# Rotary cross-retention with residual, followed by a ternary-weight gated feed-forward network

A Trainium2 kernel in raw Bass, and a series of changes to it. Each change is traced through the code, then its result is given.

The kernel walks 64 tiles of 128 rows in one software pipeline: each step works on the feed-forward part of tile s and on the retention part of tile n = s + 6, with early steps -7 to -1, a runtime loop of eight-step bodies and a tail. The sync engine queues loads and stores, GpSimd computes the rotations and the inverse deviations, the scalar engine copies PSUM and applies Silu, the vector engine does statistics, masks and quantisation, and the tensor engine does the matmuls and transposes. During the early steps the three weight matrices are loaded in four parts each, summed, rounded to ternary values and narrowed to bf16, with `ffn` and `stage_up` as staging space. The eight PSUM banks are shared among several uses. Counting semaphores order the engines against each other, and each wait names the count that it needs.

## The inputs

The reference program's inputs, by name, type and shape:

~~~text
x: float32 [16, 512, 512]
ctx_1024: float32 [16, 512, 512]
L0_ffn_w_gate: float32 [2048, 512]
L0_ffn_w_up: float32 [2048, 512]
L0_ffn_w_down: float32 [512, 2048]
~~~

## The kernel

This version passes the check below.

~~~python
import concourse.bass as bass
from concourse import mybir
from contextlib import ExitStack
import numpy as np
B, S, H = 16, 512, 512
INNER = 2048
P = 128
CH = S // P
NT = B * CH
HEADS, HD = 16, 32
GR = H // P
HPG = P // HD
NC = INNER // 512
KB = INNER // P
EPS = 1e-5
QMAX = 127.0
MAGIC = 12582912.0
LAG = 6
WPARTS = 4
BODY = 8
class Tile:
    def __init__(self, i, k):
        self.i, self.k = i, k
    def __add__(self, d):
        return Tile(self.i, self.k + d)
    def __sub__(self, d):
        return Tile(self.i, self.k - d)
    def exists(self):
        return self.i is not None or 0 <= self.k < NT
    def chunk(self):
        return self.k % CH
    def of(self, per_body, here):
        return here if self.i is None else self.i * per_body + here
    def times(self, a, b):
        return self.of(BODY * a, a * self.k + b)
    def uses(self, ring, each):
        return self.of(BODY // ring * each, each * (self.k // ring))
    def states(self, b):
        return self.of((CH - 1) * BODY // CH, (CH - 1) * (self.k // CH) + b)
FIRST = 3
LOOPS = (NT - 1 - LAG - 1 - FIRST + 1) // BODY
def wait(eng, sem, value):
    if isinstance(value, int) and value <= 0:
        return
    eng.wait_ge(sem, value)
def steps(eng, one, end=NT + 1):
    for s in range(-LAG - 1, FIRST):
        one(Tile(None, s))
    with eng.Fori(0, LOOPS) as i:
        for u in range(FIRST, FIRST + BODY):
            one(Tile(i, u))
    for s in range(FIRST + BODY * LOOPS, end):
        one(Tile(None, s))
def retention_bitffn_kernel(nc, x, ctx_in, w_gate_t, w_up_t, w_down_t, tables, causal, out):
    fp32, bf16 = mybir.dt.float32, mybir.dt.bfloat16
    ALU, ACT, AX = mybir.AluOpType, mybir.ActivationFunctionType, mybir.AxisListType
    ctx = ExitStack()
    with ctx:
        def sb(name, shape, dt=fp32):
            return ctx.enter_context(nc.sbuf_tensor(name, shape, dt))
        def sem(name):
            return ctx.enter_context(nc.semaphore(name))
        tab = sb("tab", [P, 4, CH, H])
        QCOS, QSIN, KCOS, KSIN = range(4)
        causal_sb = sb("causal_sb", [P, 512])
        ident = sb("ident", [P, P])
        identb = sb("identb", [P, P], bf16)
        ones = sb("ones", [P, P])
        neghalf = sb("neghalf", [P, 1])
        eps = sb("eps", [P, 1])
        wgu = sb("wgu", [P, 2, GR, INNER], bf16)
        wg, wu = wgu[:, 0], wgu[:, 1]
        ffn = sb("ffn", [P, 4 * INNER])
        stage_up = sb("stage_up", [P, 4 * INNER])
        wd = stage_up[:, 0:2 * INNER].bitcast(bf16).rearrange("p (k n) -> p k n", k=KB)
        wsum = sb("wsum", [P, 3 * WPARTS])
        wtot = sb("wtot", [P, 3])
        wmean = sb("wmean", [P, 3])
        winv = sb("winv", [P, 3])
        wdq = sb("wdq", [P, 3])
        x_sb = sb("x_sb", [P, 4, H])
        c_sb = sb("c_sb", [P, 4, H])
        xn = sb("xn", [P, H])
        qr = sb("qr", [P, H])
        kr = sb("kr", [P, 2, H])
        qtmp = sb("qtmp", [P, H])
        ktmp = sb("ktmp", [P, H])
        qT = sb("qT", [P, 2, H])
        kT = sb("kT", [P, 2, H])
        sm = sb("sm", [P, HPG, 512])
        st = sb("st", [P, GR, P])
        oT = sb("oT", [P, H])
        x2 = sb("x2", [P, 8, H])
        xn2 = sb("xn2", [P, H])
        xq = sb("xq", [P, H], bf16)
        xqT = sb("xqT", [P, 8, GR, P], bf16)
        bn1 = sb("bn1", [P, 6])
        mv1 = sb("mv1", [P, 2, 2])
        ve1 = sb("ve1", [P, 1])
        rstd1 = sb("rstd1", [P, 2])
        bn2 = sb("bn2", [P, 6])
        mv2 = sb("mv2", [P, 2, 2])
        ve2 = sb("ve2", [P, 1])
        rstd2 = sb("rstd2", [P, 2])
        amax = sb("amax", [P, 1])
        amaxc = sb("amaxc", [P, 8])
        ainv = sb("ainv", [P, 1])
        aqs = sb("aqs", [P, 1])
        sg = sb("sg", [P, 4])
        su = sb("su", [P, 4])
        pr = ffn[:, 0:4096].rearrange("p (b n) -> p b n", b=2)
        yb = ffn[:, 4096:5120].rearrange("p (b n) -> p b n", b=2)
        gs = ffn[:, 5120:6144].rearrange("p (b n) -> p b n", b=2)
        hq = ffn[:, 6144:7168].bitcast(bf16)
        hqT = ffn[:, 7168:8192].bitcast(bf16).rearrange("p (k n) -> p k n", k=KB)
        pm = sb("pm", [P, NC])
        pmax = sb("pmax", [P, 1])
        hm = sb("hm", [P, 1])
        hinv = sb("hinv", [P, 1])
        hqs = sb("hqs", [P, 1])
        so = sb("so", [P, 4])
        bank = [ctx.enter_context(nc.psum_tensor(f"bank{n}", [P, 512], fp32)) for n in range(8)]
        GATE_BANK, UP_BANK = [0, 2, 1, 0], [1, 0, 2, 1]
        xqT_ps = bank[2][:, 0:256].bitcast(bf16)
        dn_ps = bank[3]
        sc_ps = bank[4:8]
        oN_ps = bank[6]
        st_ps, oT_ps = bank[4], bank[5]
        hT_ps = bank[7][:, :].bitcast(bf16)
        x_loaded = [sem(f"x_loaded{n}") for n in range(4)]
        c_loaded = [sem(f"c_loaded{n}") for n in range(4)]
        ktab_loaded = [sem(f"ktab_loaded{n}") for n in range(CH)]
        qtab_loaded = [sem(f"qtab_loaded{n}") for n in range(CH)]
        causal_loaded = sem("causal_loaded")
        w_loaded = [[sem(f"w_loaded{n}_{q}") for q in range(WPARTS)] for n in range(3)]
        out_stored = [sem(f"out_stored{n}") for n in range(2)]
        consts_set = sem("consts_set")
        w_summed = sem("w_summed")
        w_total = sem("w_total")
        w_small = sem("w_small")
        w_rounded = sem("w_rounded")
        w_narrowed = sem("w_narrowed")
        w_ready = sem("w_ready")
        bn1_done, mv1_done = sem("bn1_done"), sem("mv1_done")
        ve1_done, rstd1_done = sem("ve1_done"), sem("rstd1_done")
        xn_done = sem("xn_done")
        k_products, k_rotated = sem("k_products"), sem("k_rotated")
        q_products, q_rotated = sem("q_products"), sem("q_rotated")
        q_transposed, k_transposed = sem("q_transposed"), sem("k_transposed")
        qT_copied, kT_copied = sem("qT_copied"), sem("kT_copied")
        scores_done, masked = sem("scores_done"), sem("masked")
        state_product, state_updated, state_zeroed = sem("state_product"), sem("state_updated"), sem("state_zeroed")
        attn_done, attn_copied, attn_natural = sem("attn_done"), sem("attn_copied"), sem("attn_natural")
        x2_done, bn2_done, mv2_done = sem("x2_done"), sem("bn2_done"), sem("mv2_done")
        ve2_done, rstd2_done = sem("ve2_done"), sem("rstd2_done")
        xn2_done, amax_done, amaxc_done = sem("xn2_done"), sem("amax_done"), sem("amaxc_done")
        ainv_done, aqs_done, x_rounded = sem("ainv_done"), sem("aqs_done"), sem("x_rounded")
        gu_scales = sem("gu_scales")
        xq_done, xq_transposed, xqT_copied = sem("xq_done"), sem("xq_transposed"), sem("xqT_copied")
        gate_done, up_done = sem("gate_done"), sem("up_done")
        silu_done, prod_done, pm_done = sem("silu_done"), sem("prod_done"), sem("pm_done")
        pmax_done, hm_done, hinv_done, hqs_done = sem("pmax_done"), sem("hm_done"), sem("hinv_done"), sem("hqs_done")
        h_rounded, hq_done = sem("h_rounded"), sem("hq_done")
        h_transposed, hqT_copied = sem("h_transposed"), sem("hqT_copied")
        down_done, y_done = sem("down_done"), sem("y_done")
        x_tiles = x.rearrange("b (c p) h -> (b c) p h", p=P)
        c_tiles = ctx_in.rearrange("b (c p) h -> (b c) p h", p=P)
        out_tiles = out.rearrange("b (c p) h -> (b c) p h", p=P)
        flat = "p k n -> p (k n)"
        GATE, UP, DOWN = range(3)
        weights = [(w_gate_t.rearrange("(k p) n -> p k n", p=P), ffn[:, :], wg.rearrange(flat)),
                   (w_up_t.rearrange("(k p) n -> p k n", p=P), stage_up[:, :], wu.rearrange(flat)),
                   (w_down_t.rearrange("(k p) n -> p k n", p=P), ffn[:, :], wd.rearrange(flat))]
        WCOL = 4 * INNER // WPARTS
        SUM, ROUND = range(2)
        PREPARE = [[(SUM, GATE, 0), (SUM, GATE, 1), (SUM, GATE, 2), (SUM, GATE, 3)],
                   [(SUM, UP, 0), (SUM, UP, 1), (ROUND, GATE, 0), (ROUND, GATE, 1)],
                   [(SUM, UP, 2), (SUM, UP, 3), (ROUND, GATE, 2), (ROUND, GATE, 3)],
                   [(SUM, DOWN, 0), (SUM, DOWN, 1), (ROUND, UP, 0), (ROUND, UP, 1)],
                   [(SUM, DOWN, 2), (SUM, DOWN, 3), (ROUND, UP, 2), (ROUND, UP, 3)],
                   [(ROUND, DOWN, 0), (ROUND, DOWN, 1), (ROUND, DOWN, 2), (ROUND, DOWN, 3)]]
        assert len(PREPARE) == LAG
        def early(s):
            return s.i is None and s.k < 0
        def preparation(s, q):
            return PREPARE[s.k + LAG][q] if early(s) and s.k >= -LAG else (None, None, None)
        def scaling(s):
            return (s.k + LAG) // 2 if early(s) and (s.k + LAG) % 2 == 1 and s.k >= -LAG else None
        def qk_banks(n):
            return (bank[1], bank[3]) if n.i is None and n.k <= LAG else (bank[4], bank[5])
        block = ctx.enter_context(nc.Block())
        @block.sync
        def _(sp):
            def load_x(n):
                wait(sp, x2_done, n.times(1, -3))
                sp.dma_start(x_sb[:, n.k % 4, :], x_tiles[n.times(1, 0)]).then_inc(x_loaded[n.k % 4], 16)
            def load_ctx(n):
                wait(sp, attn_done, n.times(1, -3))
                sp.dma_start(c_sb[:, n.k % 4, :], c_tiles[n.times(1, 0)]).then_inc(c_loaded[n.k % 4], 16)
            def load_tables(c, first, loaded):
                sp.dma_start(tab[:, first:first + 2, c, :],
                             tables[first:first + 2, P * c:P * (c + 1), :].rearrange("t p h -> p t h"))\
                  .then_inc(loaded[c], 16)
            def load_weight(m):
                src, stage, _ = weights[m]
                k, n = src.shape[1:]
                for q in range(WPARTS):
                    if m == DOWN:
                        sp.wait_ge(w_narrowed, GATE * WPARTS + q + 1)
                    sp.dma_start(stage[:, q * WCOL:(q + 1) * WCOL].rearrange("p (k n) -> p k n", n=n),
                                 src[:, q * k // WPARTS:(q + 1) * k // WPARTS, :]).then_inc(w_loaded[m][q], 16)
            def step(s):
                n, t = s + LAG + 1, s - 2
                if n.exists():
                    load_ctx(n)
                    if s.i is None and n.k < CH:
                        load_tables(n.k, KCOS, ktab_loaded)
                    load_x(n)
                    if s.i is None and n.k < CH:
                        load_tables(n.k, QCOS, qtab_loaded)
                if s.i is None and n.k == 0:
                    sp.dma_start(causal_sb[:, :], causal).then_inc(causal_loaded, 16)
                if s.i is None and n.k == 1:
                    load_weight(GATE)
                if s.i is None and n.k == 2:
                    load_weight(UP)
                if s.i is None and n.k == 4:
                    load_weight(DOWN)
                if t.exists():
                    wait(sp, y_done, t.times(1, 1))
                    sp.dma_start(out_tiles[t.times(1, 0)], yb[:, t.k % 2, :]).then_inc(out_stored[t.k % 2], 16)
            steps(sp, step, NT + 2)
            for slot in range(2):
                sp.wait_ge(out_stored[slot], 16 * NT // 2)
        @block.gpsimd
        def _(pool):
            g = nc.gpsimd
            g.memset(ident[:, :], 0.0).then_inc(consts_set, 1)
            g.memset(ones[:, :], 1.0).then_inc(consts_set, 1)
            g.memset(neghalf[:, :], -0.5).then_inc(consts_set, 1)
            g.memset(eps[:, :], EPS).then_inc(consts_set, 1)
            g.memset(st[:, :, :], 0.0).then_inc(consts_set, 1)
            pool.wait_ge(consts_set, 5)
            g.affine_select(out=ident[:, :], in_=ident[:, :], compare_op=ALU.not_equal, fill=1.0, base=0,
                            pattern=[[-1, P]], channel_multiplier=1).then_inc(consts_set, 1)
            pool.wait_ge(consts_set, 6)
            g.tensor_copy(identb[:, :], ident[:, :]).then_inc(consts_set, 1)
            def rstd(n, mv_done, mv, ve, ve_done, r, r_done):
                slot = n.k % 2
                wait(pool, mv_done, n.times(1, 1))
                g.tensor_tensor(ve[:, :], mv[:, slot, 1:2], eps[:, :], ALU.add).then_inc(ve_done, 1)
                wait(pool, ve_done, n.times(1, 1))
                g.tensor_tensor(r[:, slot:slot + 1], ve[:, :], neghalf[:, :], ALU.pow).then_inc(r_done, 1)
            def rotate(n, src, dst, tmp, cos, sin, products, rotated):
                pairs = lambda a: a.rearrange("p (i two) -> p i two", two=2)
                c = n.chunk()
                g.tensor_tensor(dst, src, tab[:, cos, c, :], ALU.mult).then_inc(products, 1)
                g.tensor_tensor(pairs(tmp), pairs(src)[:, :, ::-1], pairs(tab[:, sin, c, :]),
                                ALU.mult).then_inc(products, 1)
                wait(pool, products, n.times(2, 2))
                g.tensor_tensor(dst, dst, tmp, ALU.add).then_inc(rotated, 1)
            def rotate_k(n):
                slot = n.k % 4
                wait(pool, c_loaded[slot], n.uses(4, 16) + 16)
                wait(pool, attn_done, n.times(1, -1))
                if n.i is None and n.k < CH:
                    pool.wait_ge(ktab_loaded[n.k], 16)
                rotate(n, c_sb[:, slot, :], kr[:, n.k % 2, :], ktmp[:, :], KCOS, KSIN, k_products, k_rotated)
            def rotate_q(n):
                wait(pool, xn_done, n.times(1, 1))
                wait(pool, q_transposed, n.times(1, 0))
                if n.i is None and n.k < CH:
                    pool.wait_ge(qtab_loaded[n.k], 16)
                rotate(n, xn[:, :], qr[:, :], qtmp[:, :], QCOS, QSIN, q_products, q_rotated)
            def step(s):
                n = s + LAG
                if (n + 1).exists():
                    rotate_k(n + 1)
                if (n - 1).exists():
                    rstd(n - 1, mv2_done, mv2, ve2, ve2_done, rstd2, rstd2_done)
                if (n + 1).exists():
                    rotate_q(n + 1)
                if (n + 2).exists():
                    rstd(n + 2, mv1_done, mv1, ve1, ve1_done, rstd1, rstd1_done)
            rstd(Tile(None, 0), mv1_done, mv1, ve1, ve1_done, rstd1, rstd1_done)
            steps(pool, step)
        @block.scalar
        def _(act):
            a = nc.scalar
            def copy_qk(n):
                q_ps, k_ps = qk_banks(n)
                wait(act, q_transposed, n.times(1, 1))
                wait(act, attn_done, n.times(1, -1))
                a.activation(qT[:, n.k % 2, :], q_ps[:, :], ACT.Copy).then_inc(qT_copied, 1)
                wait(act, k_transposed, n.times(1, 1))
                a.activation(kT[:, n.k % 2, :], k_ps[:, :], ACT.Copy).then_inc(kT_copied, 1)
            def copy_attn(n):
                wait(act, attn_done, n.times(1, 1))
                wait(act, attn_natural, n.times(1, 0))
                a.activation(oT[:, :], oT_ps[:, :], ACT.Copy).then_inc(attn_copied, 1)
            def convert_x(n):
                wait(act, x_rounded, n.times(1, 1))
                wait(act, xq_transposed, n.times(1, 0))
                a.activation(xq[:, :], xn2[:, :], ACT.Copy, bias=-MAGIC).then_inc(xq_done, 1)
            def copy_xqT(n):
                wait(act, xq_transposed, n.times(1, 1))
                wait(act, up_done, n.times(4, -28))
                a.activation(xqT[:, n.k % 8, :, :].rearrange("p k n -> p (k n)"), xqT_ps,
                             ACT.Copy).then_inc(xqT_copied, 1)
            def silu(t, c):
                wait(act, gate_done, t.times(4, c + 1))
                if c == 0:
                    wait(act, gu_scales, t.times(2, 2))
                wait(act, prod_done, t.times(4, c - 1))
                a.activation(gs[:, c % 2, :], bank[GATE_BANK[c]][:, :], ACT.Silu,
                             scale=sg[:, t.k % 4:t.k % 4 + 1]).then_inc(silu_done, 1)
            def convert_h(t, half):
                wait(act, h_rounded, t.times(2, half + 1))
                wait(act, h_transposed, t.times(2, half - 1))
                a.activation(hq[:, 1024 * half:1024 * (half + 1)],
                             pr[:, t.k % 2, 1024 * half:1024 * (half + 1)], ACT.Copy,
                             bias=-MAGIC).then_inc(hq_done, 1)
            def copy_hT(t, half):
                wait(act, h_transposed, t.times(2, half + 1))
                wait(act, down_done, t.times(1, 0))
                a.activation(hqT[:, 8 * half:8 * (half + 1), :].rearrange("p k n -> p (k n)"), hT_ps,
                             ACT.Copy).then_inc(hqT_copied, 1)
            def prepare_weight(s, q):
                what, m, q = preparation(s, q)
                if m is None:
                    return
                _, stage, dst = weights[m]
                cols = slice(q * WCOL, (q + 1) * WCOL)
                if what == SUM:
                    act.wait_ge(w_loaded[m][q], 16)
                    wait(act, w_summed, m * WPARTS + q)
                    a.activation(x2[:, 6:8, :].rearrange("p b n -> p (b n)").bitcast(bf16), stage[:, cols], ACT.Abs,
                                 accum_out=wsum[:, m * WPARTS + q:m * WPARTS + q + 1]).then_inc(w_summed, 1)
                else:
                    act.wait_ge(w_small, 4 * m + 4)
                    a.activation(stage[:, cols], stage[:, cols], ACT.Copy, scale=winv[:, m:m + 1],
                                 bias=MAGIC).then_inc(w_rounded, 1)
            def early_step(s):
                n = s + LAG
                prepare_weight(s, 0)
                prepare_weight(s, 1)
                if (n - 1).exists():
                    convert_x(n - 1)
                    copy_xqT(n - 1)
                copy_qk(n + 1)
                prepare_weight(s, 2)
                if n.exists():
                    copy_attn(n)
                prepare_weight(s, 3)
            def step(s):
                if early(s):
                    return early_step(s)
                n = s + LAG
                if s.exists():
                    silu(s, 0)
                if n.exists() and not early(s - 1):
                    copy_qk(n)
                if (s - 1).exists():
                    copy_hT(s - 1, 0)
                if s.exists():
                    silu(s, 1)
                if (s - 1).exists():
                    copy_hT(s - 1, 1)
                if s.exists():
                    silu(s, 2)
                if (n - 1).exists():
                    convert_x(n - 1)
                if s.exists():
                    silu(s, 3)
                if (n - 1).exists():
                    copy_xqT(n - 1)
                if s.exists():
                    convert_h(s, 0)
                if n.exists():
                    copy_attn(n)
                if s.exists():
                    convert_h(s, 1)
            steps(act, step)
        @block.vector
        def _(dve):
            v = nc.vector
            def ln1_stats(n):
                slot = n.k % 4
                wait(dve, x_loaded[slot], n.uses(4, 16) + 16)
                v.bn_stats(bn1[:, :], x_sb[:, slot, :]).then_inc(bn1_done, 1)
            def ln1_wait(n):
                wait(dve, bn1_done, n.times(1, 1))
            def ln1_aggregate(n):
                v.bn_aggr(mv1[:, n.k % 2, :], bn1[:, :]).then_inc(mv1_done, 1)
            def ln1_apply(n):
                m = n.k % 2
                wait(dve, rstd1_done, n.times(1, 1))
                wait(dve, q_rotated, n.times(1, 0))
                v.tensor_scalar(xn[:, :], x_sb[:, n.k % 4, :], mv1[:, m, 0:1], rstd1[:, m:m + 1],
                                ALU.subtract, ALU.mult).then_inc(xn_done, 1)
            def mask_scores(n):
                if n.i is None and n.k == 0:
                    dve.wait_ge(causal_loaded, 16)
                wait(dve, scores_done, n.times(1, 1))
                wait(dve, attn_done, n.times(1, 0))
                for j in range(HPG):
                    v.tensor_tensor(sm[:, j, :], sc_ps[j][:, :], causal_sb[:, :], ALU.mult).then_inc(masked, 1)
            def update_state(n):
                c = n.chunk()
                if c == CH - 1:
                    return
                wait(dve, state_product, n.states(c + 1))
                wait(dve, attn_done, n.times(1, 1))
                for j in range(HPG):
                    r = slice(HD * j, HD * (j + 1))
                    new = st_ps[r, :].rearrange("p (g n) -> p g n", g=GR)[:, :, r]
                    if c == 0:
                        ins = v.tensor_copy(st[r, :, r], new)
                    else:
                        ins = v.tensor_tensor(st[r, :, r], new, st[r, :, r], ALU.add)
                ins.then_inc(state_updated, 1)
            def residual_stats(n):
                slot = n.k % 8
                wait(dve, attn_natural, n.times(1, 1))
                v.tensor_tensor(x2[:, slot, :], oN_ps[:, :], x_sb[:, n.k % 4, :], ALU.add).then_inc(x2_done, 1)
                wait(dve, x2_done, n.times(1, 1))
                v.bn_stats(bn2[:, :], x2[:, slot, :]).then_inc(bn2_done, 1)
            def ln2_wait(n):
                wait(dve, bn2_done, n.times(1, 1))
            def ln2_aggregate(n):
                v.bn_aggr(mv2[:, n.k % 2, :], bn2[:, :]).then_inc(mv2_done, 1)
            def quantise_x(n):
                m, slot = n.k % 2, n.k % 8
                wait(dve, rstd2_done, n.times(1, 1))
                wait(dve, xq_done, n.times(1, 0))
                v.tensor_scalar(xn2[:, :], x2[:, slot, :], mv2[:, m, 0:1], rstd2[:, m:m + 1],
                                ALU.subtract, ALU.mult).then_inc(xn2_done, 1)
                wait(dve, xn2_done, n.times(1, 1))
                v.tensor_reduce(amax[:, :], xn2[:, :], AX.X, ALU.max, apply_absolute_value=True).then_inc(amax_done, 1)
                wait(dve, amax_done, n.times(1, 1))
                v.tensor_scalar(amaxc[:, slot:slot + 1], amax[:, :], 1e-5, None, ALU.max).then_inc(amaxc_done, 1)
                wait(dve, amaxc_done, n.times(1, 1))
                v.reciprocal(ainv[:, :], amaxc[:, slot:slot + 1]).then_inc(ainv_done, 1)
                wait(dve, ainv_done, n.times(1, 1))
                v.tensor_scalar(aqs[:, :], ainv[:, :], QMAX, None, ALU.mult).then_inc(aqs_done, 1)
                wait(dve, aqs_done, n.times(1, 1))
                v.tensor_scalar(xn2[:, :], xn2[:, :], aqs[:, :], MAGIC, ALU.mult, ALU.add).then_inc(x_rounded, 1)
            def scales(n):
                slot, of = n.k % 4, n.k % 8
                v.tensor_scalar(sg[:, slot:slot + 1], amaxc[:, of:of + 1], wdq[:, GATE:GATE + 1], None,
                                ALU.mult).then_inc(gu_scales, 1)
                v.tensor_scalar(su[:, slot:slot + 1], amaxc[:, of:of + 1], wdq[:, UP:UP + 1], None,
                                ALU.mult).then_inc(gu_scales, 1)
            def product(t, c):
                wait(dve, up_done, t.times(4, c + 1))
                wait(dve, silu_done, t.times(4, c + 1))
                if c == 0:
                    wait(dve, hq_done, t.times(2, -2))
                cols = pr[:, t.k % 2, 512 * c:512 * (c + 1)]
                v.tensor_tensor(cols, bank[UP_BANK[c]][:, :], gs[:, c % 2, :], ALU.mult).then_inc(prod_done, 1)
                wait(dve, prod_done, t.times(4, c + 1))
                v.tensor_reduce(pm[:, c:c + 1], cols, AX.X, ALU.max, apply_absolute_value=True).then_inc(pm_done, 1)
            def quantise_h(t):
                slot = t.k % 4
                wait(dve, pm_done, t.times(4, 4))
                v.tensor_reduce(pmax[:, :], pm[:, :], AX.X, ALU.max).then_inc(pmax_done, 1)
                wait(dve, gu_scales, t.times(2, 2))
                wait(dve, pmax_done, t.times(1, 1))
                v.tensor_scalar(hm[:, :], pmax[:, :], su[:, slot:slot + 1], 1e-5, ALU.mult, ALU.max).then_inc(hm_done, 1)
                wait(dve, hm_done, t.times(1, 1))
                v.reciprocal(hinv[:, :], hm[:, :]).then_inc(hinv_done, 1)
                v.tensor_scalar(so[:, slot:slot + 1], hm[:, :], wdq[:, DOWN:DOWN + 1], None, ALU.mult)
                wait(dve, hinv_done, t.times(1, 1))
                v.tensor_scalar(hqs[:, :], hinv[:, :], su[:, slot:slot + 1], QMAX, ALU.mult, ALU.mult).then_inc(hqs_done, 1)
                wait(dve, hqs_done, t.times(1, 1))
                for half in range(2):
                    cols = pr[:, t.k % 2, 1024 * half:1024 * (half + 1)]
                    v.tensor_scalar(cols, cols, hqs[:, :], MAGIC, ALU.mult, ALU.add).then_inc(h_rounded, 1)
            def finish(t):
                wait(dve, down_done, t.times(1, 1))
                wait(dve, out_stored[t.k % 2], t.uses(2, 16))
                v.scalar_tensor_tensor(out=yb[:, t.k % 2, :], in0=dn_ps[:, :], scalar=so[:, t.k % 4:t.k % 4 + 1],
                                       in1=x2[:, t.k % 8, :], op0=ALU.mult, op1=ALU.add).then_inc(y_done, 1)
            def scale_weight(s):
                m = scaling(s)
                if m is None:
                    return
                one, before = slice(m, m + 1), 4 * m
                dve.wait_ge(w_total, m + 1)
                v.reduce_sum(wtot[:, one], bank[0][:, 0:WPARTS], AX.X).then_inc(w_small, 1)
                dve.wait_ge(w_small, before + 1)
                v.tensor_scalar(wmean[:, one], wtot[:, one], 1.0 / (H * INNER), 1e-5, ALU.mult, ALU.max).then_inc(w_small, 1)
                dve.wait_ge(w_small, before + 2)
                v.tensor_scalar(wdq[:, one], wmean[:, one], 1.0 / QMAX, None, ALU.mult).then_inc(w_small, 1)
                v.reciprocal(winv[:, one], wmean[:, one]).then_inc(w_small, 1)
            def prepare_weight(s, q):
                what, m, q = preparation(s, q)
                if what != ROUND:
                    return
                _, stage, dst = weights[m]
                cols, part = slice(q * WCOL, (q + 1) * WCOL), m * WPARTS + q + 1
                dve.wait_ge(w_rounded, part)
                v.tensor_scalar(dst[:, cols], stage[:, cols], MAGIC, 1.0, ALU.subtract, ALU.min).then_inc(w_narrowed, 1)
                dve.wait_ge(w_narrowed, part)
                v.tensor_scalar(dst[:, cols], dst[:, cols], -1.0, None, ALU.max).then_inc(w_ready, 1)
            def step(s):
                n = s + LAG
                if (n + 1).exists():
                    ln1_apply(n + 1)
                if s.exists():
                    product(s, 0)
                if (n - 1).exists():
                    residual_stats(n - 1)
                    ln2_wait(n - 1)
                if s.exists():
                    product(s, 1)
                if (n - 1).exists():
                    ln2_aggregate(n - 1)
                scale_weight(s)
                if (n + 2).exists():
                    ln1_stats(n + 2)
                    ln1_wait(n + 2)
                if (n - 1).exists():
                    quantise_x(n - 1)
                if (n + 2).exists():
                    ln1_aggregate(n + 2)
                if (s + 1).exists():
                    scales(s + 1)
                if s.exists():
                    product(s, 2)
                if n.exists():
                    mask_scores(n)
                for q in range(WPARTS):
                    prepare_weight(s, q)
                if s.exists():
                    product(s, 3)
                    quantise_h(s)
                if (s - 1).exists():
                    finish(s - 1)
                if n.exists():
                    update_state(n)
            dve.wait_ge(consts_set, 7)
            ln1_stats(Tile(None, 0))
            ln1_wait(Tile(None, 0))
            ln1_aggregate(Tile(None, 0))
            steps(dve, step)
        @block.tensor
        def _(pe):
            mm = nc.tensor.matmul
            def transpose_qk(n):
                q_ps, k_ps = qk_banks(n)
                wait(pe, q_rotated, n.times(1, 1))
                if q_ps is bank[4]:
                    wait(pe, masked, n.times(4, 0))
                    wait(pe, state_updated, (n - 1).states(min((n - 1).chunk(), 2) + 1))
                else:
                    wait(pe, qT_copied, n.times(1, 0))
                for g in range(GR):
                    last = nc.tensor.transpose(q_ps[:, P * g:P * (g + 1)], qr[:, P * g:P * (g + 1)], ident[:, :])
                last.then_inc(q_transposed, 1)
                wait(pe, k_rotated, n.times(1, 1))
                if k_ps is bank[5]:
                    wait(pe, attn_copied, n.times(1, 0))
                else:
                    wait(pe, kT_copied, n.times(1, 0))
                for g in range(GR):
                    last = nc.tensor.transpose(k_ps[:, P * g:P * (g + 1)], kr[:, n.k % 2, P * g:P * (g + 1)],
                                               ident[:, :])
                last.then_inc(k_transposed, 1)
            def transpose_attn(n):
                wait(pe, attn_copied, n.times(1, 1))
                wait(pe, masked, n.times(4, 4))
                for g in range(GR):
                    last = nc.tensor.transpose(oN_ps[:, P * g:P * (g + 1)], oT[:, P * g:P * (g + 1)], ident[:, :])
                last.then_inc(attn_natural, 1)
            def transpose_h(t, half, n):
                wait(pe, hq_done, t.times(2, half + 1))
                if half == 0:
                    wait(pe, masked, min(4 * NT, n.times(4, 0)) if n.i is None else n.times(4, 0))
                else:
                    wait(pe, hqT_copied, t.times(2, 1))
                for k in range(8):
                    last = nc.tensor.transpose(hT_ps[:, P * k:P * (k + 1)],
                                               hq[:, 1024 * half + P * k:1024 * half + P * (k + 1)], identb[:, :])
                last.then_inc(h_transposed, 1)
            def scores(n, t, half):
                if half == 0:
                    wait(pe, qT_copied, n.times(1, 1))
                    wait(pe, kT_copied, n.times(1, 1))
                    if qk_banks(n)[0] is not bank[4]:
                        wait(pe, state_updated, (n - 1).states(min((n - 1).chunk(), 2) + 1))
                        wait(pe, attn_copied, n.times(1, 0))
                    wait(pe, x2_done, n.times(1, 0))
                    wait(pe, hqT_copied, t.times(2, 0))
                for g in range(2 * half, 2 * half + 2):
                    cols = slice(P * g, P * (g + 1))
                    for j in range(HPG):
                        r = slice(HD * j, HD * (j + 1))
                        last = mm(sc_ps[j][:, cols], kT[r, n.k % 2, cols], qT[r, n.k % 2, cols], start=True, stop=True)
                if half == 1:
                    last.then_inc(scores_done, 1)
            def attend(n):
                slot, c = n.k % 4, n.chunk()
                wait(pe, c_loaded[slot], n.uses(4, 16) + 16)
                wait(pe, masked, n.times(4, 1))
                if c < CH - 1:
                    for g in range(GR):
                        cols = slice(P * g, P * (g + 1))
                        last = mm(st_ps[:, cols], kr[:, n.k % 2, cols], c_sb[:, slot, cols], start=True, stop=True)
                    last.then_inc(state_product, 1)
                wait(pe, masked, n.times(4, 4))
                for g in range(GR):
                    for j in range(HPG):
                        last = mm(oT_ps[HD * j:HD * (j + 1), P * g:P * (g + 1)],
                                  c_sb[:, slot, P * g + HD * j:P * g + HD * (j + 1)],
                                  sm[:, j, P * g:P * (g + 1)], start=(g == 0), stop=(c == 0), skip_group_check=True)
                if c > 0:
                    wait(pe, state_updated, n.states(c))
                    for g in range(GR):
                        cols = slice(P * g, P * (g + 1))
                        last = mm(oT_ps[:, cols], st[:, g, :], qT[:, n.k % 2, cols], start=False, stop=True,
                                  skip_group_check=True)
                last.then_inc(attn_done, 1)
            def transpose_xq(n, t):
                wait(pe, xq_done, n.times(1, 1))
                wait(pe, prod_done, min(4 * NT, t.times(4, 3)) if t.i is None else t.times(4, 3))
                for g in range(GR):
                    last = nc.tensor.transpose(xqT_ps[:, P * g:P * (g + 1)], xq[:, P * g:P * (g + 1)], identb[:, :])
                last.then_inc(xq_transposed, 1)
            def gate(t, c):
                cols = slice(512 * c, 512 * (c + 1))
                if c == 0:
                    wait(pe, xqT_copied, t.times(1, 1))
                if c == 0:
                    wait(pe, silu_done, t.times(4, 0))
                elif c >= 2:
                    wait(pe, prod_done, t.times(4, c - 1))
                for k in range(GR):
                    last = mm(bank[GATE_BANK[c]][:, :], xqT[:, t.k % 8, k, :], wg[:, k, cols], start=(k == 0), stop=(k == GR - 1))
                last.then_inc(gate_done, 1)
            def up(t, c):
                cols = slice(512 * c, 512 * (c + 1))
                if c == 0:
                    wait(pe, prod_done, t.times(4, 0))
                else:
                    wait(pe, silu_done, t.times(4, c))
                for k in range(GR):
                    last = mm(bank[UP_BANK[c]][:, :], xqT[:, t.k % 8, k, :], wu[:, k, cols], start=(k == 0), stop=(k == GR - 1))
                last.then_inc(up_done, 1)
            def down(t):
                wait(pe, hqT_copied, t.times(2, 2))
                wait(pe, y_done, t.times(1, 0))
                for k in range(KB):
                    last = mm(dn_ps[:, :], hqT[:, k, :], wd[:, k, :], start=(k == 0), stop=(k == KB - 1))
                last.then_inc(down_done, 1)
            def total_weight(s):
                m = scaling(s)
                if m is None:
                    return
                pe.wait_ge(w_summed, WPARTS * (m + 1))
                mm(bank[0][:, 0:WPARTS], ones[:, :], wsum[:, m * WPARTS:(m + 1) * WPARTS],
                   start=True, stop=True).then_inc(w_total, 1)
            def early_step(s):
                n = s + LAG
                if (n - 1).exists():
                    transpose_attn(n - 1)
                if n.exists():
                    scores(n, s, 0)
                    scores(n, s, 1)
                total_weight(s)
                if (n - 1).exists():
                    transpose_xq(n - 1, s)
                transpose_qk(n + 1)
                if n.exists():
                    attend(n)
            def step(s):
                if early(s):
                    return early_step(s)
                n = s + LAG
                if s.i is None and s.k == 0:
                    pe.wait_ge(w_ready, 3 * WPARTS)
                    pe.wait_ge(qT_copied, LAG + 1)
                    pe.wait_ge(kT_copied, LAG + 1)
                if s.exists():
                    gate(s, 0)
                    up(s, 0)
                if n.exists() and not early(s - 1):
                    transpose_qk(n)
                if (n - 1).exists():
                    transpose_attn(n - 1)
                if (s - 1).exists():
                    transpose_h(s - 1, 0, n)
                if s.exists():
                    gate(s, 1)
                    up(s, 1)
                if (s - 1).exists():
                    transpose_h(s - 1, 1, n)
                if s.exists():
                    gate(s, 2)
                    up(s, 2)
                if n.exists():
                    scores(n, s, 0)
                if s.exists():
                    gate(s, 3)
                if n.exists():
                    scores(n, s, 1)
                if s.exists():
                    up(s, 3)
                if (n - 1).exists():
                    transpose_xq(n - 1, s)
                if (s - 1).exists():
                    down(s - 1)
                if n.exists():
                    attend(n)
            pe.wait_ge(consts_set, 7)
            steps(pe, step)
def xpos_tables():
    f = np.float32
    half = HD // 2
    lin = np.linspace(f(np.log(1.0 / 32.0)), f(np.log(1.0 / 512.0)), HEADS, dtype=f)
    gam = (f(1.0) - np.exp(lin)).astype(np.float64)
    base = ((np.arange(0, HD, 2, dtype=f) + f(0.4 * HD)) / f(1.4 * HD)).astype(np.float64)
    inv_freq = f(1.0) / np.power(f(10000.0), np.arange(half, dtype=f) / f(half))
    pos = np.arange(S, dtype=f)
    angle = (pos[:, None] * inv_freq[None, :]).astype(f).astype(np.float64)
    p64 = np.arange(S, dtype=np.float64)
    scale = base[None, :] ** (p64 / 512.0)[:, None]
    decay = gam[None, :] ** p64[:, None]
    sign = np.array([-1.0, 1.0])
    res = []
    for down in (False, True):
        amp = decay[:, :, None] * scale[:, None, :]
        if down:
            amp = 1.0 / amp
        c = np.repeat((np.cos(angle)[:, None, :] * amp)[..., None], 2, axis=-1)
        s = (np.sin(angle)[:, None, :] * amp)[..., None] * sign
        res += [c.reshape(S, H), s.reshape(S, H)]
    return np.stack(res).astype(f)
_OUT = ((B, S, H), 'float32')
def kernel(x, ctx_1024, L0_ffn_w_gate, L0_ffn_w_up, L0_ffn_w_down):
    import numpy as _np
    import concourse.bacc as _bacc
    from concourse import mybir as _mybir
    from concourse.bass_utils import run_bass_kernel_spmd as _run
    key, query = _np.arange(P)[:, None], _np.arange(P)[None, :]
    given = {
        "x": _np.ascontiguousarray(x),
        "ctx": _np.ascontiguousarray(ctx_1024),
        "w_gate_t": _np.ascontiguousarray(_np.asarray(L0_ffn_w_gate).T),
        "w_up_t": _np.ascontiguousarray(_np.asarray(L0_ffn_w_up).T),
        "w_down_t": _np.ascontiguousarray(_np.asarray(L0_ffn_w_down).T),
        "tables": xpos_tables(),
        "causal": _np.tile((key <= query).astype(_np.float32), (1, GR)),
    }
    nc = _bacc.Bacc("TRN2", target_bir_lowering=False, num_devices=1)
    arrays, args = {}, []
    for name, a in given.items():
        arrays[f"in_{name}"] = a
        args.append(nc.dram_tensor(f"in_{name}", a.shape, _mybir.dt.from_np(a.dtype), kind="ExternalInput").ap())
    shape, dtype = _OUT
    args.append(nc.dram_tensor("out_0", shape, _mybir.dt.from_np(_np.dtype(dtype)), kind="ExternalOutput").ap())
    retention_bitffn_kernel(nc, *args)
    r = _run(nc, [arrays], core_ids=[0])
    return r.results[0]["out_0"]
~~~

## The check

Each version is built for the chip and then run in the instruction-level simulator with its race detector on. The run must end, and the outputs must be finite and agree with the reference within bounds. A version can fail by a data race (a PSUM bank conflict among them), a semaphore race, a deadlock, NaN or inf, wrong values, a read of memory that it has not written, or a refusal by the build. The simulator fills memory that was never written with NaN and refuses most reads of bytes that still belong to an earlier tile.

## Change 1, to the kernel above

~~~diff
--- before.py
+++ after.py
@@ -122,9 +122,9 @@
         bank = [ctx.enter_context(nc.psum_tensor(f"bank{n}", [P, 512], fp32)) for n in range(8)]
         GATE_BANK, UP_BANK = [0, 2, 1, 0], [1, 0, 2, 1]
         xqT_ps = bank[2][:, 0:256].bitcast(bf16)
+        total_ps = bank[2][:, 256:256 + WPARTS]
         dn_ps = bank[3]
         sc_ps = bank[4:8]
-        oN_ps = bank[6]
         st_ps, oT_ps = bank[4], bank[5]
         hT_ps = bank[7][:, :].bitcast(bf16)
         x_loaded = [sem(f"x_loaded{n}") for n in range(4)]
@@ -186,6 +186,11 @@
             return PREPARE[s.k + LAG][q] if early(s) and s.k >= -LAG else (None, None, None)
         def scaling(s):
             return (s.k + LAG) // 2 if early(s) and (s.k + LAG) % 2 == 1 and s.k >= -LAG else None
+        def narrowing(s):
+            last = [part for part in PREPARE[s.k + LAG - 1] if part[0] == ROUND] if early(s) and s.k > -LAG else []
+            return last + ([part for part in PREPARE[-1] if part[0] == ROUND] if s.i is None and s.k == -1 else [])
+        def attn_bank(n):
+            return bank[0] if early(n - LAG + 1) else bank[6]
         def qk_banks(n):
             return (bank[1], bank[3]) if n.i is None and n.k <= LAG else (bank[4], bank[5])
         block = ctx.enter_context(nc.Block())
@@ -201,10 +206,10 @@
                 sp.dma_start(tab[:, first:first + 2, c, :],
                              tables[first:first + 2, P * c:P * (c + 1), :].rearrange("t p h -> p t h"))\
                   .then_inc(loaded[c], 16)
-            def load_weight(m):
+            def load_weight(m, parts):
                 src, stage, _ = weights[m]
                 k, n = src.shape[1:]
-                for q in range(WPARTS):
+                for q in parts:
                     if m == DOWN:
                         sp.wait_ge(w_narrowed, GATE * WPARTS + q + 1)
                     sp.dma_start(stage[:, q * WCOL:(q + 1) * WCOL].rearrange("p (k n) -> p k n", n=n),
@@ -221,11 +226,13 @@
                 if s.i is None and n.k == 0:
                     sp.dma_start(causal_sb[:, :], causal).then_inc(causal_loaded, 16)
                 if s.i is None and n.k == 1:
-                    load_weight(GATE)
+                    load_weight(GATE, range(WPARTS))
                 if s.i is None and n.k == 2:
-                    load_weight(UP)
-                if s.i is None and n.k == 4:
-                    load_weight(DOWN)
+                    load_weight(UP, range(WPARTS))
+                if s.i is None and n.k == 5:
+                    load_weight(DOWN, (0, 1))
+                if s.i is None and n.k == 6:
+                    load_weight(DOWN, (2, 3))
                 if t.exists():
                     wait(sp, y_done, t.times(1, 1))
                     sp.dma_start(out_tiles[t.times(1, 0)], yb[:, t.k % 2, :]).then_inc(out_stored[t.k % 2], 16)
@@ -422,7 +429,7 @@
             def residual_stats(n):
                 slot = n.k % 8
                 wait(dve, attn_natural, n.times(1, 1))
-                v.tensor_tensor(x2[:, slot, :], oN_ps[:, :], x_sb[:, n.k % 4, :], ALU.add).then_inc(x2_done, 1)
+                v.tensor_tensor(x2[:, slot, :], attn_bank(n)[:, :], x_sb[:, n.k % 4, :], ALU.add).then_inc(x2_done, 1)
                 wait(dve, x2_done, n.times(1, 1))
                 v.bn_stats(bn2[:, :], x2[:, slot, :]).then_inc(bn2_done, 1)
             def ln2_wait(n):
@@ -487,7 +494,7 @@
                     return
                 one, before = slice(m, m + 1), 4 * m
                 dve.wait_ge(w_total, m + 1)
-                v.reduce_sum(wtot[:, one], bank[0][:, 0:WPARTS], AX.X).then_inc(w_small, 1)
+                v.reduce_sum(wtot[:, one], total_ps, AX.X).then_inc(w_small, 1)
                 dve.wait_ge(w_small, before + 1)
                 v.tensor_scalar(wmean[:, one], wtot[:, one], 1.0 / (H * INNER), 1e-5, ALU.mult, ALU.max).then_inc(w_small, 1)
                 dve.wait_ge(w_small, before + 2)
@@ -569,9 +576,12 @@
                 last.then_inc(k_transposed, 1)
             def transpose_attn(n):
                 wait(pe, attn_copied, n.times(1, 1))
-                wait(pe, masked, n.times(4, 4))
+                if attn_bank(n) is bank[6]:
+                    wait(pe, masked, n.times(4, 4))
+                else:
+                    wait(pe, x2_done, n.times(1, 0))
                 for g in range(GR):
-                    last = nc.tensor.transpose(oN_ps[:, P * g:P * (g + 1)], oT[:, P * g:P * (g + 1)], ident[:, :])
+                    last = nc.tensor.transpose(attn_bank(n)[:, P * g:P * (g + 1)], oT[:, P * g:P * (g + 1)], ident[:, :])
                 last.then_inc(attn_natural, 1)
             def transpose_h(t, half, n):
                 wait(pe, hq_done, t.times(2, half + 1))
@@ -590,7 +600,8 @@
                     if qk_banks(n)[0] is not bank[4]:
                         wait(pe, state_updated, (n - 1).states(min((n - 1).chunk(), 2) + 1))
                         wait(pe, attn_copied, n.times(1, 0))
-                    wait(pe, x2_done, n.times(1, 0))
+                    if not early(n - LAG):
+                        wait(pe, x2_done, n.times(1, 0))
                     wait(pe, hqT_copied, t.times(2, 0))
                 for g in range(2 * half, 2 * half + 2):
                     cols = slice(P * g, P * (g + 1))
@@ -657,8 +668,9 @@
                 m = scaling(s)
                 if m is None:
                     return
+                wait(pe, xqT_copied, s.k + LAG - 1)
                 pe.wait_ge(w_summed, WPARTS * (m + 1))
-                mm(bank[0][:, 0:WPARTS], ones[:, :], wsum[:, m * WPARTS:(m + 1) * WPARTS],
+                mm(total_ps, ones[:, :], wsum[:, m * WPARTS:(m + 1) * WPARTS],
                    start=True, stop=True).then_inc(w_total, 1)
             def early_step(s):
                 n = s + LAG
@@ -669,6 +681,8 @@
                     scores(n, s, 1)
                 total_weight(s)
                 if (n - 1).exists():
+                    if scaling(s) is not None:
+                        pe.wait_ge(w_small, 4 * scaling(s) + 1)
                     transpose_xq(n - 1, s)
                 transpose_qk(n + 1)
                 if n.exists():
~~~

The change moves early attention transposes to `bank[0]` and weight totals to `total_ps` in `bank[2]`, skips an early `x2_done` wait in `scores`, and splits the `DOWN` load over two later steps. Two things are to be checked: whether every early reader of `bank[0]` finishes before `gate` first writes it, and whether `total_ps` and `xqT_ps` accesses in `bank[2]` never overlap in time.

In steps -5 to -1 `attn_bank` returns `bank[0]` for tiles 0 to 4. There `transpose_attn` waits on `x2_done` for n, one increment per finished read by `residual_stats`. The last early read is tile 4 in step -1. The vector engine waits `x2_done` for 5 before its `bn_stats`, and later in that step the four `DOWN` parts bring `w_ready` to 12. `pe.wait_ge(w_ready, 3 * WPARTS)` stands before the first `gate(s, 0)`, so all five reads are over.

`total_ps` and `xqT_ps` are disjoint columns, but the Trainium skill's page "PSUM — Partial Sum Buffer" forbids two engines in one bank and quadrant at once even so. `total_weight` runs in steps -5, -3 and -1 and asks `xqT_copied` for 0, 2 and 4, the number of tiles transposed before it. Its reader, `reduce_sum`, makes the first of four `w_small` increments per weight. `transpose_xq` then waits for `w_small` 1, 5 or 9, so the accesses alternate.

The `x2_done` wait skipped in early `scores` guarded `bank[6]`, which no early `transpose_attn` writes now.

Verdict: it passes the check.

Result: the version passed the check.

## Change 2, on top of change 1

~~~diff
--- before.py
+++ after.py
@@ -206,10 +206,10 @@
                 sp.dma_start(tab[:, first:first + 2, c, :],
                              tables[first:first + 2, P * c:P * (c + 1), :].rearrange("t p h -> p t h"))\
                   .then_inc(loaded[c], 16)
-            def load_weight(m, parts):
+            def load_weight(m):
                 src, stage, _ = weights[m]
                 k, n = src.shape[1:]
-                for q in parts:
+                for q in range(WPARTS):
                     if m == DOWN:
                         sp.wait_ge(w_narrowed, GATE * WPARTS + q + 1)
                     sp.dma_start(stage[:, q * WCOL:(q + 1) * WCOL].rearrange("p (k n) -> p k n", n=n),
@@ -226,13 +226,11 @@
                 if s.i is None and n.k == 0:
                     sp.dma_start(causal_sb[:, :], causal).then_inc(causal_loaded, 16)
                 if s.i is None and n.k == 1:
-                    load_weight(GATE, range(WPARTS))
+                    load_weight(GATE)
                 if s.i is None and n.k == 2:
-                    load_weight(UP, range(WPARTS))
-                if s.i is None and n.k == 5:
-                    load_weight(DOWN, (0, 1))
-                if s.i is None and n.k == 6:
-                    load_weight(DOWN, (2, 3))
+                    load_weight(UP)
+                if s.i is None and n.k == 4:
+                    load_weight(DOWN)
                 if t.exists():
                     wait(sp, y_done, t.times(1, 1))
                     sp.dma_start(out_tiles[t.times(1, 0)], yb[:, t.k % 2, :]).then_inc(out_stored[t.k % 2], 16)
@@ -500,10 +498,7 @@
                 dve.wait_ge(w_small, before + 2)
                 v.tensor_scalar(wdq[:, one], wmean[:, one], 1.0 / QMAX, None, ALU.mult).then_inc(w_small, 1)
                 v.reciprocal(winv[:, one], wmean[:, one]).then_inc(w_small, 1)
-            def prepare_weight(s, q):
-                what, m, q = preparation(s, q)
-                if what != ROUND:
-                    return
+            def narrow_weight(m, q):
                 _, stage, dst = weights[m]
                 cols, part = slice(q * WCOL, (q + 1) * WCOL), m * WPARTS + q + 1
                 dve.wait_ge(w_rounded, part)
@@ -537,8 +532,8 @@
                     product(s, 2)
                 if n.exists():
                     mask_scores(n)
-                for q in range(WPARTS):
-                    prepare_weight(s, q)
+                for _, m, q in narrowing(s):
+                    narrow_weight(m, q)
                 if s.exists():
                     product(s, 3)
                     quantise_h(s)
~~~

The change issues all four `DOWN` loads at `n.k == 4` and has the vector engine narrow each rounded weight part through `narrowing`, one step later except at the last early step. Two things are to be checked: whether `narrowing` yields every `ROUND` part exactly once and in order, and whether the `w_narrowed` waits in `load_weight` can be met without any load queued behind them.

`narrowing(s)` takes the `ROUND` entries of `PREPARE[s.k + LAG - 1]`: none in step -5, `GATE` 0 and 1 in step -4, `GATE` 2 and 3 in step -3, `UP` 0 and 1 in step -2. Step -1 gives `UP` 2 and 3, then all four `DOWN` parts from `PREPARE[-1]`. That is 12 parts, each once, in the order of the `w_rounded` counts 1 to 12.

The sync engine reaches `load_weight(DOWN)` at `n.k == 4`, behind `load_x` of tile 4. Parts 0 and 1 pass after vector step -4, which leaves `w_narrowed` at 2. Part 2 needs 3, and that increment is `GATE` 2 in vector step -3.

Earlier in the same vector step stands `ln1_stats(n + 2)` for tile 5. It asks `x_loaded[1]` for 32, and tile 1 gave only 16. The load of tile 5 is issued at `n.k == 5`, behind the parked `DOWN` part 2 on the same engine. The sync engine waits for the vector engine, which waits for the sync engine, so neither moves again.

Verdict: it deadlocks.

Result: the version deadlocked.

~~~text
DeadlockException: Deadlock detected!
simulate(): machine quiescent with 16 timeline(s) still parked — deadlock:
  Core 0: SP waits for DVE, DVE waits for SP.
  The program has branches, so an instruction said to be still to come may never run.
  Core 0: SP is stuck at I-86 (DMACopy, kernel.py:215): w_narrowed (Sem136) is 2 and must be >= 3. DVE I-2171 (TensorScalarPtr, kernel.py:505) would add 1, but comes 14 instructions after I-2148, where DVE is stuck; 9 more instructions would add to it.
  Core 0: DVE is stuck at I-2148 (BNStats, kernel.py:395): x_loaded1 (Sem101) is 16 and must be >= 32. SP I-92 (DMACopy, kernel.py:201) would add 16, but comes 3 instructions after I-86, where SP is stuck; 4 more instructions would add to it.
  Core
~~~

## Change 3, on top of change 1

~~~diff
--- before.py
+++ after.py
@@ -500,10 +500,7 @@
                 dve.wait_ge(w_small, before + 2)
                 v.tensor_scalar(wdq[:, one], wmean[:, one], 1.0 / QMAX, None, ALU.mult).then_inc(w_small, 1)
                 v.reciprocal(winv[:, one], wmean[:, one]).then_inc(w_small, 1)
-            def prepare_weight(s, q):
-                what, m, q = preparation(s, q)
-                if what != ROUND:
-                    return
+            def narrow_weight(m, q):
                 _, stage, dst = weights[m]
                 cols, part = slice(q * WCOL, (q + 1) * WCOL), m * WPARTS + q + 1
                 dve.wait_ge(w_rounded, part)
@@ -537,8 +534,8 @@
                     product(s, 2)
                 if n.exists():
                     mask_scores(n)
-                for q in range(WPARTS):
-                    prepare_weight(s, q)
+                for _, m, q in narrowing(s):
+                    narrow_weight(m, q)
                 if s.exists():
                     product(s, 3)
                     quantise_h(s)
@@ -600,8 +597,7 @@
                     if qk_banks(n)[0] is not bank[4]:
                         wait(pe, state_updated, (n - 1).states(min((n - 1).chunk(), 2) + 1))
                         wait(pe, attn_copied, n.times(1, 0))
-                    if not early(n - LAG):
-                        wait(pe, x2_done, n.times(1, 0))
+                    wait(pe, x2_done, n.times(1, 0))
                     wait(pe, hqT_copied, t.times(2, 0))
                 for g in range(2 * half, 2 * half + 2):
                     cols = slice(P * g, P * (g + 1))
~~~

The change narrows each rounded weight part through `narrowing`, a step later except at the last early step, and makes `scores` wait on `x2_done` in every step. Two things are to be checked: whether the split `DOWN` loads' `w_narrowed` waits are met without loads queued behind them, and whether `residual_stats` can raise `x2_done` without needing the `scores` that wait for it.

`narrowing` raises `w_narrowed` to 2 in vector step -4 and to 4 in step -3. Ahead of it in those steps `ln1_stats(n + 2)` needs x tiles 4 and 5. The sync engine issues tile 5 at `n.k == 5` before `DOWN` 0 and 1, which wait for 1 and 2. It issues tile 6 at `n.k == 6` before `DOWN` 2 and 3, which wait for 3 and 4. The `w_rounded` counts 1 to 4 come from scalar steps -5 and -4, and the scalar engine first asks for `DOWN` data in step -3. Every need is queued ahead of the wait that it feeds.

Early `scores(n, s, 0)` waits on `x2_done` for n, which `residual_stats(n - 1)` raises. That read needs `attn_natural` at n, from `transpose_attn(n - 1)`, issued before `scores` in the same tensor step. The transpose needs `copy_attn(n - 1)` from the previous scalar step. Ahead of the read, the vector engine has `ln1_apply(n + 1)`, fed by GpSimd's previous step, and work on `scores(n - 1)` and `attend(n - 1)`, already issued. Nothing there needs `scores(n)`.

Verdict: it passes the check.

Result: the version passed the check.

## Change 4, to the kernel above

~~~diff
--- before.py
+++ after.py
@@ -340,26 +340,13 @@
                     act.wait_ge(w_small, 4 * m + 4)
                     a.activation(stage[:, cols], stage[:, cols], ACT.Copy, scale=winv[:, m:m + 1],
                                  bias=MAGIC).then_inc(w_rounded, 1)
-            def early_step(s):
+            def step(s):
                 n = s + LAG
+                if s.exists():
+                    silu(s, 0)
+                if n.exists():
+                    copy_qk(n)
                 prepare_weight(s, 0)
-                prepare_weight(s, 1)
-                if (n - 1).exists():
-                    convert_x(n - 1)
-                    copy_xqT(n - 1)
-                copy_qk(n + 1)
-                prepare_weight(s, 2)
-                if n.exists():
-                    copy_attn(n)
-                prepare_weight(s, 3)
-            def step(s):
-                if early(s):
-                    return early_step(s)
-                n = s + LAG
-                if s.exists():
-                    silu(s, 0)
-                if n.exists() and not early(s - 1):
-                    copy_qk(n)
                 if (s - 1).exists():
                     copy_hT(s - 1, 0)
                 if s.exists():
@@ -370,6 +357,7 @@
                     silu(s, 2)
                 if (n - 1).exists():
                     convert_x(n - 1)
+                prepare_weight(s, 1)
                 if s.exists():
                     silu(s, 3)
                 if (n - 1).exists():
~~~

The change removes the scalar engine's `early_step`, so one `step` serves all steps, with `copy_qk(n)` and two `prepare_weight` calls inside it. Two things are to be checked: whether every `PREPARE` entry that `w_summed` and `w_rounded` waits count is still issued, and whether `qT_copied` and `kT_copied` can reach `LAG + 1` before the scalar engine needs `gate_done`.

`PREPARE[0]`, used in step -6, holds four entries: `(SUM, GATE, 0)` to `(SUM, GATE, 3)`. The single `step` calls only `prepare_weight(s, 0)` and `prepare_weight(s, 1)`, so `GATE` 2 and 3 are never summed and `w_summed` stops at 2 after step -6.

In step -5 the scalar engine issues `copy_qk(1)` and then `(SUM, UP, 0)`, whose `wait(act, w_summed, m * WPARTS + q)` asks for 4. All increments of `w_summed` come from the scalar engine, and the remaining ones stand at or behind this wait. In step -5 the tensor engine parks at `pe.wait_ge(w_summed, WPARTS * (m + 1))`, also 4, ahead of the matmul that raises `w_total`. The vector engine then parks at `w_total` 1 in `scale_weight`, ahead of `ln1_aggregate(3)`, and GpSimd waits for that `mv1_done`. These waits all end at the scalar engine, which waits for itself.

The second place is broken too: steps -6 to -1 give six copies, and the seventh, `copy_qk(6)`, stands behind `silu(0, 0)`, which needs a `gate` that waits for 7. Step -5 comes first.

Verdict: it deadlocks.

Result: the version deadlocked.

~~~text
DeadlockException: Deadlock detected!
simulate(): machine quiescent with 27 timeline(s) still parked — deadlock:
  core 0 I-2025: parked on SemWait { wait: SyncWait { sync_type: semaphore, id: 133, ant_name: Some("w_total"), wait_mode: sem_ge_imm, wait_value: Some(1), wait_reg: None }, receive_overhead_ns: 7 }
  core 0 I-2027: parked on DeviceAcquire { device: Engine { engine: DVE, component: WAIT_STAGE }, role: OTHER, parts: DeviceParts { mask: 65535, mode: 0 } }
  core 0 I-2029: parked on DeviceAcquire { device: Engine { engine: DVE, component: WAIT_STAGE }, role: OTHER, parts: DeviceParts { mask: 65535, mode: 0 } }
  core 0 I-2030: parked on DeviceAcquire { device: Engine { engine: DVE, component: WAIT_STAGE }, role: OTHER, parts: DeviceParts { mask: 65535, mode: 0 } }
[cut]
~~~

## Change 5, to the kernel above

~~~diff
--- before.py
+++ after.py
@@ -201,10 +201,10 @@
                 sp.dma_start(tab[:, first:first + 2, c, :],
                              tables[first:first + 2, P * c:P * (c + 1), :].rearrange("t p h -> p t h"))\
                   .then_inc(loaded[c], 16)
-            def load_weight(m):
+            def load_weight(m, parts):
                 src, stage, _ = weights[m]
                 k, n = src.shape[1:]
-                for q in range(WPARTS):
+                for q in parts:
                     if m == DOWN:
                         sp.wait_ge(w_narrowed, GATE * WPARTS + q + 1)
                     sp.dma_start(stage[:, q * WCOL:(q + 1) * WCOL].rearrange("p (k n) -> p k n", n=n),
@@ -221,11 +221,13 @@
                 if s.i is None and n.k == 0:
                     sp.dma_start(causal_sb[:, :], causal).then_inc(causal_loaded, 16)
                 if s.i is None and n.k == 1:
-                    load_weight(GATE)
+                    load_weight(GATE, range(WPARTS))
                 if s.i is None and n.k == 2:
-                    load_weight(UP)
-                if s.i is None and n.k == 4:
-                    load_weight(DOWN)
+                    load_weight(UP, range(WPARTS))
+                if s.i is None and n.k == 5:
+                    load_weight(DOWN, (0, 1))
+                if s.i is None and n.k == 6:
+                    load_weight(DOWN, (2, 3))
                 if t.exists():
                     wait(sp, y_done, t.times(1, 1))
                     sp.dma_start(out_tiles[t.times(1, 0)], yb[:, t.k % 2, :]).then_inc(out_stored[t.k % 2], 16)
~~~

The change gives `load_weight` a list of parts and issues the `DOWN` load in two halves, at `n.k == 5` and `n.k == 6`, instead of whole at `n.k == 4`. Two things are to be checked: whether each half can be issued without progress that depends on its own `w_loaded` semaphores, and whether each part's `w_narrowed` wait still protects the `GATE` data staged in `ffn`.

The first half, at `n.k == 5`, stands behind waits for `attn_done` 2 and `x2_done` 2, met by `attend(1)` in step -5 and `residual_stats(1)` in step -4. Its `w_narrowed` counts 1 and 2 come from vector step -5. The scalar engine first asks for `w_loaded` of `DOWN` 0 and 1 in step -3.

The second half, at `n.k == 6`, needs `attn_done` 3 from step -4 and `x2_done` 3 from `residual_stats(2)` in vector step -3, which rests on `copy_attn(2)` of scalar step -4. Counts 3 and 4 come from vector step -4. `DOWN` 2 and 3 are first asked for in step -2, so neither half waits on its own data.

`GATE` and `DOWN` both stage in `ffn`, part q at the same 2048 columns. The wait is `GATE * WPARTS + q + 1`, that is q + 1. The vector engine raises that count with the `tensor_scalar` that reads `stage[:, cols]`, after `w_rounded` showed the scalar engine's rewrite finished; the second `tensor_scalar` touches only `dst`. Each `GATE` part is consumed before its columns are reloaded.

Verdict: it passes the check.

Result: the version passed the check.
